# First-block weight quantisation: the group mean leaves PSUM on the Scalar engine into a double-buffered bf16 scale, and the Vector engine clamps it in SBUF

A Trainium2 kernel in raw Bass, reviewed for correctness before it was run.

## The reference

~~~python
import numpy as np
import jax
import jax.numpy as jnp
def _softmax(x, axis=-1):
    return jax.nn.softmax(x, axis=axis)
def _gelu(x):
    return jax.nn.gelu(x, approximate=True)
def _silu(x):
    return jax.nn.silu(x)
def _sigmoid(x):
    return jax.nn.sigmoid(x)
def _layernorm(x, axis=-1, eps=1e-05):
    m = jnp.mean(x, axis=axis, keepdims=True)
    v = jnp.var(x, axis=axis, keepdims=True)
    return (x - m) / jnp.sqrt(v + eps)
def _scatter_add(tgt, idx, src, axis=0):
    return tgt.at[idx].add(src)
def _segment_sum(src, seg, n):
    return jax.ops.segment_sum(src, seg, n)
kernel_name = 'mk_adaln_ffn_d2_seqx_r4_659ede'
def setup_inputs(seed: int=0):
    np.random.seed(seed)
    _w = jnp.asarray
    def _rec_inputs():
        import jax
        import jax.numpy as jnp
        _rk = jax.random.key(seed)
        x = -7.109e-05 + 0.9999 * jax.random.normal(jax.random.fold_in(_rk, 1), (64, 64, 512), jnp.float32)
        _lenS = 64 - jax.random.randint(jax.random.fold_in(_rk, 7), (64,), 0, max(1, 64 // 4) + 1, jnp.int32)
        _lenS2 = 64 - jax.random.randint(jax.random.fold_in(_rk, 8), (64,), 0, max(1, 64 // 4) + 1, jnp.int32)
        itok_B_0_7 = jax.random.randint(jax.random.fold_in(_rk, 11), (64,), 0, 8, jnp.int32)
        itok_B_0_6 = jax.random.randint(jax.random.fold_in(_rk, 12), (64,), 0, 7, jnp.int32)
        return (x, itok_B_0_7, itok_B_0_6)
    x, itok_B_0_7, itok_B_0_6 = _rec_inputs()
    def _L0_cond_setup():
        import jax, jax.numpy as jnp
        import numpy as np
        B, C, D, T, N_SUBJECTS = (128, 64, 64, 512, 8)
        key = jax.random.key(seed)
        kx, ks, kw = jax.random.split(key, 3)
        x = jax.random.normal(kx, (B, C, T), dtype=jnp.float32)
        subjects = jax.random.randint(ks, (B,), 0, N_SUBJECTS, dtype=jnp.int64)
        weights = jax.random.normal(kw, (N_SUBJECTS, C, D), dtype=jnp.float32) * (1.0 / C ** 0.5)
        return {'x': x, 'subjects': subjects, 'weights': weights}
    _L0_cond_all = _L0_cond_setup()
    _L0_cond_in = {k: v for k, v in _L0_cond_all.items() if k in ('weights',)}
    del _L0_cond_all
    def _L0_ffn_setup():
        import jax, jax.numpy as jnp
        import numpy as np
        GROUP_SIZE = 64
        def ternary_quant(w_fp32, g=GROUP_SIZE):
            w = w_fp32.astype(jnp.bfloat16)
            w_g = w.reshape(-1, g)
            scale = jnp.clip(jnp.mean(jnp.abs(w_g), axis=-1, keepdims=True), 1e-08, None)
            q = jnp.clip(jnp.round(w_g / scale), -1, 1)
            w_hat = (q * scale).reshape(w.shape)
            return w + jax.lax.stop_gradient(w_hat - w)
        def rms_norm(x):
            eps = jnp.finfo(x.dtype).eps.astype(jnp.float32)
            xf = x.astype(jnp.float32)
            inv = jax.lax.rsqrt(jnp.mean(xf * xf, axis=-1, keepdims=True) + eps)
            return (xf * inv).astype(x.dtype)
        key = jax.random.key(seed)
        k1, k2, k3 = jax.random.split(key, 3)
        B, S, D = (2, 512, 512)
        H = 4 * D
        x = jax.random.normal(k1, (B, S, D), dtype=jnp.float32).astype(jnp.bfloat16)
        w_gate_up = jax.random.normal(k2, (2 * H, D), dtype=jnp.float32) * 0.02
        w_proj = jax.random.normal(k3, (D, H), dtype=jnp.float32) * 0.02
        return {'x': x, 'w_gate_up': w_gate_up, 'w_proj': w_proj}
    _L0_ffn_all = _L0_ffn_setup()
    _L0_ffn_in = {k: v for k, v in _L0_ffn_all.items() if k in ('w_gate_up', 'w_proj')}
    del _L0_ffn_all
    def _L1_cond_setup():
        import jax, jax.numpy as jnp
        import numpy as np
        B, T, D_IN, D_OUT = (16, 512, 512, 512)
        N_ADAPTERS, RANK = (8, 16)
        key = jax.random.key(seed)
        k_x, k_w, k_a, k_b, k_s, k_idx = jax.random.split(key, 6)
        x = jax.random.normal(k_x, (B, T, D_IN), dtype=jnp.float32)
        W = jax.random.normal(k_w, (D_OUT, D_IN), dtype=jnp.float32) * (1.0 / np.sqrt(D_IN))
        A = jax.random.normal(k_a, (N_ADAPTERS, RANK, D_IN), dtype=jnp.float32) * 0.02
        Bm = jax.random.normal(k_b, (N_ADAPTERS, D_OUT, RANK), dtype=jnp.float32) * 0.02
        scalings = jnp.ones((N_ADAPTERS,), dtype=jnp.float32)
        adapter_idx = jax.random.randint(k_idx, (B,), 0, N_ADAPTERS, dtype=jnp.int32)
        return {'x': x, 'W': W, 'A': A, 'Bm': Bm, 'scalings': scalings, 'adapter_idx': adapter_idx}
    _L1_cond_all = _L1_cond_setup()
    _L1_cond_in = {k: v for k, v in _L1_cond_all.items() if k in ('W', 'A', 'Bm', 'scalings')}
    del _L1_cond_all
    def _L1_ffn_setup():
        import jax, jax.numpy as jnp
        import numpy as np
        TOP_K = 2
        key = jax.random.key(seed)
        k1, k2, k3, k4, k5 = jax.random.split(key, 5)
        B, S, H, O, E = (2, 256, 512, 512, 8)
        hidden_states = jax.random.normal(k1, (B, S, H), dtype=jnp.float32)
        router_w = jax.random.normal(k2, (O * E, H), dtype=jnp.float32) * 0.02
        router_b = jnp.zeros((O * E,), dtype=jnp.float32)
        expert_w = jax.random.normal(k3, (E, O, H), dtype=jnp.float32) * 0.02
        expert_b = jnp.zeros((E, O), dtype=jnp.float32)
        return {'hidden_states': hidden_states, 'router_w': router_w, 'router_b': router_b, 'expert_w': expert_w, 'expert_b': expert_b}
    _L1_ffn_all = _L1_ffn_setup()
    _L1_ffn_in = {k: v for k, v in _L1_ffn_all.items() if k in ('router_w', 'router_b', 'expert_w', 'expert_b')}
    del _L1_ffn_all
    return {'x': x, 'itok_B_0_7': itok_B_0_7, 'itok_B_0_6': itok_B_0_6, 'L0_cond_weights': _L0_cond_in['weights'], 'L0_ffn_w_gate_up': _L0_ffn_in['w_gate_up'], 'L0_ffn_w_proj': _L0_ffn_in['w_proj'], 'L1_cond_W': _L1_cond_in['W'], 'L1_cond_A': _L1_cond_in['A'], 'L1_cond_Bm': _L1_cond_in['Bm'], 'L1_cond_scalings': _L1_cond_in['scalings'], 'L1_ffn_router_w': _L1_ffn_in['router_w'], 'L1_ffn_router_b': _L1_ffn_in['router_b'], 'L1_ffn_expert_w': _L1_ffn_in['expert_w'], 'L1_ffn_expert_b': _L1_ffn_in['expert_b']}
def reference(x, itok_B_0_7, itok_B_0_6, L0_cond_weights, L0_ffn_w_gate_up, L0_ffn_w_proj, L1_cond_W, L1_cond_A, L1_cond_Bm, L1_cond_scalings, L1_ffn_router_w, L1_ffn_router_b, L1_ffn_expert_w, L1_ffn_expert_b):
    import jax
    import jax.numpy as jnp
    def _L0_cond_ref(x, subjects, weights):
        import jax, jax.numpy as jnp
        import numpy as np
        B, C, D, T, N_SUBJECTS = (128, 64, 64, 512, 8)
        w = weights[subjects]
        out = jnp.einsum('bct,bcd->bdt', x, w)
        return out
    def _L0_ffn_ref(x, w_gate_up, w_proj):
        import jax, jax.numpy as jnp
        import numpy as np
        GROUP_SIZE = 64
        def ternary_quant(w_fp32, g=GROUP_SIZE):
            w = w_fp32.astype(jnp.bfloat16)
            w_g = w.reshape(-1, g)
            scale = jnp.clip(jnp.mean(jnp.abs(w_g), axis=-1, keepdims=True), 1e-08, None)
            q = jnp.clip(jnp.round(w_g / scale), -1, 1)
            w_hat = (q * scale).reshape(w.shape)
            return w + jax.lax.stop_gradient(w_hat - w)
        def rms_norm(x):
            eps = jnp.finfo(x.dtype).eps.astype(jnp.float32)
            xf = x.astype(jnp.float32)
            inv = jax.lax.rsqrt(jnp.mean(xf * xf, axis=-1, keepdims=True) + eps)
            return (xf * inv).astype(x.dtype)
        wq_gu = ternary_quant(w_gate_up)
        gu = jnp.einsum('bsd,hd->bsh', x, wq_gu)
        gate, up = jnp.split(gu, 2, axis=-1)
        h = jax.nn.silu(gate) * up
        hn = rms_norm(h)
        wq_p = ternary_quant(w_proj)
        return jnp.einsum('bsh,dh->bsd', hn, wq_p)
    def _L1_cond_ref(x, W, A, Bm, scalings, adapter_idx):
        import jax, jax.numpy as jnp
        import numpy as np
        B, T, D_IN, D_OUT = (16, 512, 512, 512)
        N_ADAPTERS, RANK = (8, 16)
        H = jnp.einsum('btd,od->bto', x, W)
        A_b = A[adapter_idx]
        B_b = Bm[adapter_idx]
        s_b = scalings[adapter_idx]
        xa = jnp.einsum('btd,brd->btr', x, A_b)
        delta = jnp.einsum('btr,bor->bto', xa, B_b)
        delta = jax.lax.stop_gradient(delta * s_b[:, None, None])
        return H + delta
    def _L1_ffn_ref(hidden_states, router_w, router_b, expert_w, expert_b):
        import jax, jax.numpy as jnp
        import numpy as np
        TOP_K = 2
        B, S, H = hidden_states.shape
        E, O, _ = expert_w.shape
        T = B * S
        h = hidden_states.reshape(T, H)
        logits = (h @ router_w.T + router_b).reshape(T, O, E)
        probs = jax.nn.softmax(logits.astype(jnp.float32), axis=-1)
        w, sel = jax.lax.top_k(probs, TOP_K)
        w = w / jnp.sum(w, axis=-1, keepdims=True)
        w = w.astype(h.dtype)
        t_idx = jnp.arange(T)[:, None, None]
        c = jnp.zeros((T, E), dtype=h.dtype).at[t_idx, sel].add(w)
        expert_out = jnp.einsum('th,eoh->teo', h, expert_w) + expert_b[None, :, :]
        final = jnp.einsum('te,teo->to', c, expert_out)
        return final.reshape(B, S, O)
    x = x + _L0_ffn_ref(_L0_cond_ref(x, itok_B_0_7, L0_cond_weights), L0_ffn_w_gate_up, L0_ffn_w_proj)
    x = x + _L1_ffn_ref(_L1_cond_ref(x, L1_cond_W, L1_cond_A, L1_cond_Bm, L1_cond_scalings, itok_B_0_6), L1_ffn_router_w, L1_ffn_router_b, L1_ffn_expert_w, L1_ffn_expert_b)
    return x
_drawn_inputs = setup_inputs
def setup_inputs(seed=0):
    import zlib
    import numpy as np
    out = dict(_drawn_inputs(seed))
    spreads = {'L1_cond_scalings': (1.0, 0.2),
     'L1_ffn_router_b': (0.0, 0.1),
     'L1_ffn_expert_b': (0.0, 0.1)}
    factors = {}
    for name, (base, spread) in spreads.items():
        noise = np.random.default_rng([zlib.crc32(name.encode()), seed]).standard_normal(out[name].shape)
        drawn = base * np.exp(spread * noise) if base else spread * noise
        out[name] = jnp.asarray(drawn.astype(out[name].dtype))
    for name, factor in factors.items():
        out[name] = (out[name] * factor).astype(out[name].dtype)
    return out
~~~

## The kernel before

This version passed the check below.

Parts that the change does not touch are left out, as marked.

~~~python
from contextlib import ExitStack
import concourse.bass as bass
from concourse import mybir
F32 = mybir.dt.float32
F32R = mybir.dt.float32r
BF16 = mybir.dt.bfloat16
I32 = mybir.dt.int32
U16 = mybir.dt.uint16
ALU = mybir.AluOpType
ACT = mybir.ActivationFunctionType
AX = mybir.AxisListType
P = 128
D = 512
DC = D // P
NB_SAMPLES = 64
C = 64
T = NB_SAMPLES * C
BLK = 512
SUB = BLK // P
NBLK = T // BLK
SPB = BLK // C
HID = 4 * D
HC = HID // P
GROUP = 64
E = 8
RANK = 16
NT = T // P
PT = 8
KT = 12
KD = 2
EPS = 1.1920928955078125e-07
SCALE_FLOOR = 1.0011717677116394e-08
UW = 2 * D
UNITS = [u for j in range(HC) for u in ([("up", j), ("down", j // 2)] if j % 2 == 0 else [("up", j)])]
NU = len(UNITS)
def units_of(j):
    return [k for k, u in enumerate(UNITS) if u == ("up", j) or (j % 2 == 0 and u == ("down", j // 2))]
FRONT_AT = {1: ("t0",), 2: ("t1",), 3: ("xa",), 5: ("h0",), 7: ("h1",)}
def names_in_order(first):
    mix = ["mix0", "mix1"]
    if first:
        q = []
        for j in range(HC):
            q.append(f"gu{j}")
            if j + 2 < HC:
                q += [f"q{k}" for k in units_of(j + 2)]
        return ["q0", "q1", "q2"] + mix + q
    names = mix + ["ss"]
# ... lines 49 to 52 left out
FIRST = names_in_order(True)
REST = names_in_order(False)
TAIL = ["ss", "t0", "t1", "xa", "h0", "h1"]
def use(i, name):
    if isinstance(i, int):
        if i == 0:
# ... lines 59 to 67 left out
def build(nc, x, idx7, idx6, cond_w, w_ffn, WcT, AT, Bt, scal, rwT, rb, ewT, eb, out):
    h_dram = nc.dram_tensor("h_scratch", (NT, P, DC, 2, P), F32, kind="Internal").ap()
    lead_dram = nc.dram_tensor("lead_scratch", (NT, P, D), F32, kind="Internal").ap()
    code_dram = nc.dram_tensor("code_scratch", (NT, P, 2 * D), BF16, kind="Internal").ap()
    x1_dram = nc.dram_tensor("x1_scratch", (T, D), F32, kind="Internal").ap()
    root = ExitStack()
    with root:
        def sb(name, shape, dt, ctx=root):
            return ctx.enter_context(nc.sbuf_tensor(name, shape, dt))
        def pb(name, shape, ctx=root, dt=F32):
            return ctx.enter_context(nc.psum_tensor(name, shape, dt))
        def sem(name):
            return root.enter_context(nc.semaphore(name))
# ... lines 81 to 89 left out
        b_hi = sb("b_hi", [P, D], F32R, pa)
        b_lo = sb("b_lo", [P, D], F32R, pa)
        x_res = sb("x_res", [P, SUB, D], F32, pa)
        x_mix = sb("x_mix", [P, SUB, D], F32, pa)
        mixw = sb("mixw", [P, SUB, P], F32, pa)
        y_hi = sb("y_hi", [P, DC, BLK], F32R, pa)
        y_lo = sb("y_lo", [P, DC, BLK], F32R, pa)
        gate = sb("gate", [P, 2, BLK], F32, pa)
        hid = sb("hid", [P, 2, BLK], F32, pa)
        hid_hi = sb("hid_hi", [P, 2, BLK], F32R, pa)
        hid_lo = sb("hid_lo", [P, 2, BLK], F32R, pa)
        sq = sb("sq", [P, BLK], F32, pa)
        sumsq = sb("sumsq", [P, BLK], F32, pa)
        ones_col = sb("ones_col", [P, 1], F32, pa)
        var = sb("var", [P, SUB], F32, pa)
        inv = sb("inv", [P, SUB], F32, pa)
        minus_half = sb("minus_half", [P, SUB], F32, pa)
        subject_i = sb("subject_i", [1, NB_SAMPLES], I32, pa)
        idx_i = sb("idx_i", [P, NB_SAMPLES], I32, pa)
        adapter_i = sb("adapter_i", [P, 1], I32, pa)
        adapter_f = sb("adapter_f", [P, 1], F32, pa)
        scal_sb = sb("scal_sb", [P, 1], F32, pa)
        lmask = sb("lmask", [P, NB_SAMPLES], F32, pa)
        pq = ExitStack()
        q_raw = sb("q_raw", [P, 3, UW], F32, pq)
        q_mag = sb("q_mag", [P, 3, UW], BF16, pq)
        q_sign = sb("q_sign", [P, 3, UW], BF16, pq)
        q_scale = sb("q_scale", [P, UW], BF16, pq)
        q_gap = sb("q_gap", [P, UW], BF16, pq)
        q_res = sb("q_res", [P, 2, UW], BF16, pq)
        pq.close()
        x1t_hi = sb("x1t_hi", [P, DC, BLK], F32R, pa)
        x1t_lo = sb("x1t_lo", [P, DC, BLK], F32R, pa)
        xa = sb("xa", [P, BLK], F32, pa)
        xa_hi = sb("xa_hi", [P, BLK], F32R, pa)
        xa_lo = sb("xa_lo", [P, BLK], F32R, pa)
        ht = sb("ht", [P, 2, 2, BLK], F32R, pa)
        slot = [pb(f"slot{s}", [P, 2, BLK], pa) for s in range(2)]
        pj = [pb(f"pj{s}", [P, D], pa) for s in range(SUB)]
        pa.close()
        pbc = ExitStack()
        raw_stack = ExitStack()
        rraw = sb("rraw", [P, E, DC, D], F32, raw_stack)
        raw_stack.close()
        rw_lo = sb("rw_lo", [P, E, DC, D], F32R, pbc)
        rw_hi = sb("rw_hi", [P, E, DC, D], F32R, pbc)
        hb = sb("hb", [P, 2, DC, 2, P], F32R, pbc)
        p2 = ExitStack()
        HO = D // 2
        bias_sb = sb("bias_sb", [P, 2, E, HO], F32, p2)
        wts = sb("wts", [P, 2, 2, D], F32, p2)
        pow_id = sb("pow_id", [P, E, P], BF16, p2)
        one_col = sb("one_col", [P, 1], F32, p2)
        lead_in = sb("lead_in", [P, 2, D], F32, p2)
        code_in = sb("code_in", [P, 2, 2, D], BF16, p2)
# ... lines 145 to 151 left out
        L = sb("L", [P, 2, E, HO], F32, p2)
# ... lines 153 to 179 left out
        lm = sem("lm")
        ident_ready = sem("ident_ready")
        w_hi_ready = sem("w_hi_ready")
        w_lo_ready = sem("w_lo_ready")
        subject_in = sem("subject_in")
        xmix_in = sem("xmix_in")
        mixw_in = sem("mixw_in")
        xres_in = sem("xres_in")
        qraw_in = [sem(f"qraw_in{b}") for b in range(3)]
        filled = sem("filled")
        drained = sem("drained")
        act_half = sem("act_half")
        gate_ready = sem("gate_ready")
        hi_ready = sem("hi_ready")
        sq_ready = sem("sq_ready")
        lo_ready = sem("lo_ready")
        ss_ready = sem("ss_ready")
        proj_done = sem("proj_done")
        inv_ready = sem("inv_ready")
        x1_ready = sem("x1_ready")
        x1_stored = sem("x1_stored")
        xa_masked = sem("xa_masked")
        xa_hi_ready = sem("xa_hi_ready")
        h_stored = sem("h_stored")
        q_in = sem("q_in")
        q_step = sem("q_step")
        q_done = sem("q_done")
        w_done = sem("w_done")
        rraw_in = [sem(f"rraw_in{e}") for e in range(E)]
        rhi = sem("rhi")
        rlo = sem("rlo")
        braw_in = sem("braw_in")
        b_const = sem("b_const")
        seeded = sem("seeded")
        hb_in = [sem("hb_in0"), sem("hb_in1")]
        plane_filled = sem("plane_filled")
        evac = sem("evac")
        tour = sem("tour")
        lead_ready = sem("lead_ready")
        spilled = sem("spilled")
        signs = sem("signs")
        code_done = sem("code_done")
        code_read = sem("code_read")
        dec = sem("dec")
        eraw_in = [sem(f"eraw_in{e}") for e in range(E)]
        ehi = sem("ehi")
        elo = sem("elo")
        eb_in = sem("eb_in")
        x1_in = [sem("x1_in0"), sem("x1_in1")]
        ex_filled = sem("ex_filled")
        w_ready = sem("w_ready")
        spill_in = [sem("spill_in0"), sem("spill_in1")]
        summed = sem("summed")
        bias_step = sem("bias_step")
        exp_step = sem("exp_step")
        out_done = [sem("out_done0"), sem("out_done1")]
        block = root.enter_context(nc.Block())
        A_USES = len(FIRST) + (NBLK - 1) * len(REST) + len(TAIL)
        def l1_use(l, name):
            return use(l + 1, name)
        def act_halves(i, k):
            if isinstance(i, int) and i == 0:
# ... lines 242 to 247 left out
        XB = x.rearrange("(i s p) t -> i p s t", s=SUB, p=P)
        X1B = x1_dram.rearrange("(i s p) t -> i p s t", s=SUB, p=P)
        HB = h_dram.rearrange("(i s) p c v k -> i c v p s k", s=SUB)
        HT = h_dram.rearrange("n p c v k -> n p (c v k)")
        OT = out.rearrange("(n p) d -> n p d", p=P)
        X1T = x1_dram.rearrange("(n p) d -> n p d", p=P)
        RWT = rwT.rearrange("(c p) (e o) -> e p c o", p=P, o=D)
        EWT = ewT.rearrange("(c p) (e o) -> e p c o", p=P, o=D)
# ... lines 256 to 262 left out
        def _(sp):
# ... lines 264 to 289 left out
            with sp.Fori(1, NBLK) as i:
                mixed = sp.snap(use(i - 1, "mix1")[0] + 1)
                sp.wait_ge(drained, mixed)
                sp.dma_start(x_mix[:, :, :], one(XB, i)).then_inc(xmix_in, 16)
                gather_mix(i)
            sp.wait_ge(drained, use(NBLK - 1, f"gu{HC - 1}")[0] + 1)
            sp.dma_start(bias_sb[:, :, :, :], rb).then_inc(braw_in, 16)
            for e in range(E):
                sp.dma_start(rraw[:, e, :, :], RWT[e]).then_inc(rraw_in[e], 16)
                if e == 3:
                    sp.wait_ge(filled, use(NBLK, "t1")[0] + 1)
                    sp.wait_ge(x1_stored, 16 * NBLK)
                    load_h(0, 0)
# ... lines 303 to 362 left out
        def _(pool):
# ... lines 364 to 370 left out
            def power(i):
                pool.wait_ge(drained, use(i + 1, "ss")[0] + 1)
                if not (isinstance(i, int) and i == 0):
                    pool.wait_ge(x1_ready, i * SUB)
                nc.gpsimd.tensor_tensor(inv[:, :], var[:, :], minus_half[:, :], ALU.pow).then_inc(inv_ready, 1)
            power(0)
            with pool.Fori(1, NBLK - 1) as i:
                power(i)
            power(NBLK - 1)
        @block.scalar
        def _(act):
            def small_weights():
                act.wait_ge(raw_small, 48)
                nc.scalar.activation(wc_hi[:, :, :], x_res[:, :, :], ACT.Copy).then_inc(w_hi_ready, 1)
                nc.scalar.activation(a_hi[:, :, :], hid[:, 0, :].rearrange("p (c n) -> p c n", c=DC), ACT.Copy).then_inc(w_hi_ready, 1)
                nc.scalar.activation(b_hi[:, :], hid[:, 1, :], ACT.Copy).then_inc(w_hi_ready, 1)
            def mix(i):
                for u in range(2):
                    n, s = use(i, f"mix{u}")
                    act.wait_ge(filled, n + 1)
                    nc.scalar.activation(y_hi[:, 2 * u:2 * u + 2, :], slot[s % 2][:, :, :], ACT.Copy)\
                        .then_inc(act_half, 1)
            def quant_in(k):
                act.wait_ge(qraw_in[k % 3], 16 * (k // 3 + 1))
                if k >= 3:
                    act.wait_ge(q_done, k - 2)
                nc.scalar.activation(q_mag[:, k % 3, :], q_raw[:, k % 3, :], ACT.Abs).then_inc(q_in, 1)
                nc.scalar.activation(q_sign[:, k % 3, :], q_raw[:, k % 3, :], ACT.Sign).then_inc(q_in, 1)
            def quant_out(k):
                act.wait_ge(q_done, k + 1)
                what, j = UNITS[k]
                if what == "up":
                    nc.scalar.activation(wgu[:, :, 2 * j * P:(2 * j + 2) * P],
                                         q_res[:, k % 2, :].rearrange("p (c k) -> p c k", c=DC), ACT.Copy).then_inc(w_done, 1)
                else:
                    nc.scalar.activation(wpj[:, 2 * j:2 * j + 2, :],
                                         q_res[:, k % 2, :].rearrange("p (c k) -> p c k", c=2), ACT.Copy).then_inc(w_done, 1)
            def silu(i, j):
                n, s = use(i, f"gu{j}")
                act.wait_ge(filled, n + 1)
                if not (isinstance(i, int) and j < 2):
                    act.wait_ge(drained, (use(i, f"gu{j - 2}")[0] if j >= 2 else use(i, "mix0")[0]) + 1)
                nc.scalar.activation(gate[:, j % 2, :], slot[s % 2][:, 0, :], ACT.Silu).then_inc(gate_ready, 1)
            def hidden(i, j):
                act.wait_ge(drained, use(i, f"gu{j}")[0] + 1)
                if not (isinstance(i, int) and j < 2):
                    act.wait_ge(proj_done, i * HC + (j - 1))
                nc.scalar.activation(hid_hi[:, j % 2, :], hid[:, j % 2, :], ACT.Copy).then_inc(hi_ready, 1)
                if not (isinstance(i, int) and j == 0):
                    act.wait_ge(ss_ready, i * HC + j)
                nc.scalar.activation(sq[:, :], hid[:, j % 2, :], ACT.Square).then_inc(sq_ready, 1)
            def turn(l, u):
                n, s = l1_use(l, f"t{u}")
                act.wait_ge(filled, n + 1)
                nc.scalar.activation(x1t_hi[:, 2 * u:2 * u + 2, :], slot[s % 2][:, :, :], ACT.Copy).then_inc(act_half, 1)
                if u == 1 and not (isinstance(l, int) and l == NBLK - 1):
                    act.wait_ge(x1_stored, (l + 1) * 16)
                    act.dma_start(x_res[:, :, :], one(XB, l + 1)).then_inc(xres_in, 16)
            def adapt(l):
                act.wait_ge(xa_masked, l + 1)
                nc.scalar.activation(xa_hi[:, :], xa[:, :], ACT.Copy).then_inc(xa_hi_ready, 1)
            def copy_h(l, u):
                n, s = l1_use(l, f"h{u}")
                act.wait_ge(filled, n + 1)
                if u == 1:
                    act.wait_ge(h_stored, l * 128 + 64)
                nc.scalar.activation(ht[:, :, 0, :], slot[s % 2][:, :, :], ACT.Copy).then_inc(act_half, 1)
            def send_h(l, u):
                n, s = l1_use(l, f"h{u}")
                act.wait_ge(drained, n + 1)
                for b in range(2):
                    for v in range(2):
                        dst = HB[l, 2 * u + b, v] if isinstance(l, int) else \
                            HB[bass.ds(l, 1), 2 * u + b, v].rearrange("z p s k -> (z p) s k")
                        act.dma_start(dst, ht[:, b, v, :].bitcast(F32).rearrange("p (s k) -> p s k", k=P))\
                            .then_inc(h_stored, 16)
            def store_h(l, u):
                copy_h(l, u)
                send_h(l, u)
            def store_x1(i):
                act.wait_ge(x1_ready, (i + 1) * SUB)
                act.dma_start(one(X1B, i), x_res[:, :, :]).then_inc(x1_stored, 16)
            for k in range(3):
                quant_in(k)
            quant_out(0)
            small_weights()
            mix(0)
            quant_in(3)
            for j in range(HC):
                if j == 0:
                    quant_out(1)
                silu(0, j)
                for k in units_of(j + 1):
                    quant_out(k)
                hidden(0, j)
                for k in units_of(j + 2):
                    if k + 1 < NU and k + 1 > 3:
                        quant_in(k + 1)
            with act.Fori(1, NBLK) as i:
                mix(i)
                for j in range(HC):
                    silu(i, j)
                    if j == 0:
                        store_x1(i - 1)
                    hidden(i, j)
                    if j in (1, 2):
                        turn(i - 1, j - 1)
                    if j == 3:
                        adapt(i - 1)
                    if j == 5:
                        store_h(i - 1, 0)
                    if j == 7:
                        store_h(i - 1, 1)
                act.wait_ge(h_stored, i * 128)
            def split_router(e):
                act.wait_ge(rraw_in[e], 16)
                nc.scalar.activation(rw_hi[:, e, :, :], rraw[:, e, :, :], ACT.Copy).then_inc(rhi, 1)
            act.wait_ge(proj_done, NBLK * HC)
            split_router(0)
            store_x1(NBLK - 1)
            turn(NBLK - 1, 0)
            turn(NBLK - 1, 1)
            split_router(1)
# ... lines 494 to 505 left out
            def seed(s, b):
                nc.scalar.activation(plane[b][:, :, :], bias_sb[:, s, 2 * b:2 * b + 2, :], ACT.Copy).then_inc(seeded, 1)
            def evacuate(n, s, planes=range(4)):
                for b in planes:
                    act.wait_ge(plane_filled, n * PT + (4 * s + b + 1))
                    nc.scalar.activation(L[:, s, 2 * b:2 * b + 2, :], plane[b][:, :, :], ACT.Copy).then_inc(evac, 1)
                    if not (isinstance(n, int) and n == NT - 1 and s == 1):
                        act.wait_ge(evac, n * PT + (4 * s + b + 1))
                        seed(1 - s, b)
            def stand(n, s):
# ... lines 516 to 520 left out
                act.wait_ge(signs, n * 4 + (2 * s + 1))
                nc.scalar.activation(sgn[:, s, :], sgn[:, s, :], ACT.Relu, scale=255.0, bias=one_col[:, :]).then_inc(signs, 1)
            def router(n, u):
                evacuate(n, 0)
# ... lines 525 to 528 left out
            def weigh(n, u, trip):
# ... lines 530 to 532 left out
                nc.scalar.activation(wts[:, u, 0, :], lead_in[:, u, :], ACT.Sigmoid).then_inc(w_ready, 1)
                nc.scalar.activation(wts[:, u, 1, :], lead_in[:, u, :], ACT.Sigmoid, scale=-1.0).then_inc(w_ready, 1)
            act.wait_ge(drained, A_USES - 1)
            seed(0, 0)
            seed(0, 1)
            act.wait_ge(drained, A_USES)
            seed(0, 2)
            seed(0, 3)
# ... lines 541 to 551 left out
            def split_expert(e):
                act.wait_ge(eraw_in[e], 16)
                nc.scalar.activation(ew_hi[:, e, :, :], eraw[:, e, :, :], ACT.Copy).then_inc(ehi, 1)
            evacuate(NT - 1, 0)
            stand(NT - 2, 1)
# ... lines 557 to 581 left out
        def _(dve):
# ... lines 583 to 585 left out
            dve.wait_ge(dconst, 3)
            for g in range(P // GROUP):
                o = slice(g * GROUP, (g + 1) * GROUP)
                nc.vector.memset(group_mean[o, o], 1.0 / GROUP).then_inc(dconst, 1)
            def small_weights():
                dve.wait_ge(w_hi_ready, 3)
                nc.vector.tensor_tensor(wc_lo[:, :, :], x_res[:, :, :], wc_hi[:, :, :].bitcast(F32), ALU.subtract).then_inc(w_lo_ready, 1)
                nc.vector.tensor_tensor(a_lo[:, :, :], hid[:, 0, :].rearrange("p (c n) -> p c n", c=DC),
                                        a_hi[:, :, :].bitcast(F32), ALU.subtract).then_inc(w_lo_ready, 1)
                nc.vector.tensor_tensor(b_lo[:, :], hid[:, 1, :], b_hi[:, :].bitcast(F32), ALU.subtract).then_inc(w_lo_ready, 1)
                dve.wait_ge(small_in, 32)
                dve.wait_ge(consts, 1)
                nc.vector.tensor_scalar(adapter_i[:, :], adapter_i[:, :], 4, None, ALU.logical_shift_right).then_inc(lm, 1)
                nc.vector.tensor_copy(lmask[:, :], idx_i[:, :]).then_inc(lm, 1)
                dve.wait_ge(lm, 2)
                nc.vector.tensor_copy(adapter_f[:, :], adapter_i[:, :]).then_inc(lm, 1)
                dve.wait_ge(lm, 3)
                nc.vector.tensor_scalar(lmask[:, :], lmask[:, :], adapter_f[:, 0:1], scal_sb[:, 0:1],
                                        ALU.is_equal, ALU.mult).then_inc(lm, 1)
            def mix(i):
                for u in range(2):
                    n, s = use(i, f"mix{u}")
                    dve.wait_ge(act_half, act_halves(i, u) + 1)
                    nc.vector.tensor_tensor(y_lo[:, 2 * u:2 * u + 2, :], slot[s % 2][:, :, :],
                                            y_hi[:, 2 * u:2 * u + 2, :].bitcast(F32), ALU.subtract).then_inc(drained, 1)
            def quant(k):
                n, s = use(0, f"q{k}")
                dve.wait_ge(filled, n + 1)
                mag, sign, res_k = q_mag[:, k % 3, :], q_sign[:, k % 3, :], q_res[:, k % 2, :]
                nc.vector.tensor_scalar(q_scale[:, :], slot[s % 2][:, :, :].rearrange("p a n -> p (a n)"),
                                        SCALE_FLOOR, None, ALU.max).then_inc(drained, 1)
                dve.wait_ge(drained, n + 1)
                nc.vector.tensor_tensor(q_gap[:, :], q_scale[:, :], mag, ALU.subtract).then_inc(q_step, 1)
                if k >= 2:
                    dve.wait_ge(w_done, k - 1)
                dve.wait_ge(q_step, 4 * k + 1)
                nc.vector.tensor_tensor(res_k, q_gap[:, :], mag, ALU.add).then_inc(q_step, 1)
                nc.vector.tensor_tensor(q_gap[:, :], q_gap[:, :], mag, ALU.is_lt).then_inc(q_step, 1)
                dve.wait_ge(q_step, 4 * k + 3)
                nc.vector.tensor_tensor(res_k, res_k, q_gap[:, :], ALU.mult).then_inc(q_step, 1)
                dve.wait_ge(q_step, 4 * k + 4)
                dve.wait_ge(q_in, 2 * k + 2)
                nc.vector.tensor_tensor(res_k, res_k, sign, ALU.mult).then_inc(q_done, 1)
            def product(i, j):
                n, s = use(i, f"gu{j}")
                dve.wait_ge(gate_ready, i * HC + (j + 1))
                if not (isinstance(i, int) and j < 2):
                    dve.wait_ge(sq_ready, i * HC + (j - 1))
                    dve.wait_ge(lo_ready, i * HC + (j - 1))
                elif j == 0:
                    dve.wait_ge(w_lo_ready, 3)
                nc.vector.tensor_tensor(hid[:, j % 2, :], gate[:, j % 2, :], slot[s % 2][:, 1, :], ALU.mult).then_inc(drained, 1)
            def low_and_squares(i, j):
                dve.wait_ge(hi_ready, i * HC + (j + 1))
                if not (isinstance(i, int) and j < 2):
                    dve.wait_ge(proj_done, i * HC + (j - 1))
                nc.vector.tensor_tensor(hid_lo[:, j % 2, :], hid[:, j % 2, :], hid_hi[:, j % 2, :].bitcast(F32),
                                        ALU.subtract).then_inc(lo_ready, 1)
                dve.wait_ge(sq_ready, i * HC + (j + 1))
                if j == 0:
                    if not isinstance(i, int):
                        dve.wait_ge(filled, use(i, "ss")[0] + 1)
                    nc.vector.tensor_copy(sumsq[:, :], sq[:, :]).then_inc(ss_ready, 1)
                else:
# ... lines 650 to 654 left out
            def finish(i):
                n, s = use(i + 1, "ss")
                dve.wait_ge(filled, n + 1)
                dve.wait_ge(proj_done, (i + 1) * HC)
                if not (isinstance(i, int) and i == 0):
                    dve.wait_ge(inv_ready, i)
                nc.vector.tensor_scalar(var[:, :], slot[s % 2][:, 0, 0:SUB], 1.0 / HID, EPS, ALU.mult, ALU.add).then_inc(drained, 1)
                dve.wait_ge(inv_ready, i + 1)
                dve.wait_ge(xres_in, 16 * (i + 1))
# ... lines 664 to 666 left out
            def turn(l, u):
                n, s = l1_use(l, f"t{u}")
                dve.wait_ge(act_half, l1_halves(l, u) + 1)
                nc.vector.tensor_tensor(x1t_lo[:, 2 * u:2 * u + 2, :], slot[s % 2][:, :, :],
                                        x1t_hi[:, 2 * u:2 * u + 2, :].bitcast(F32), ALU.subtract).then_inc(drained, 1)
            def adapt(l):
                n, s = l1_use(l, "xa")
                dve.wait_ge(filled, n + 1)
                if isinstance(l, int):
                    m = lmask[:, l * SPB:(l + 1) * SPB]
                else:
                    m = lmask[:, bass.ds(l * SPB, SPB)]
                nc.vector.tensor_tensor(xa[:, :].rearrange("p (b c) -> p b c", c=C),
                                        slot[s % 2][:, 0, :].rearrange("p (b c) -> p b c", c=C),
                                        m.unsqueeze(2).to_broadcast([P, SPB, C]), ALU.mult).then_inc(xa_masked, 1)
                dve.wait_ge(xa_hi_ready, l + 1)
                nc.vector.tensor_tensor(xa_lo[:, :], xa[:, :], xa_hi[:, :].bitcast(F32), ALU.subtract).then_inc(drained, 1)
            def split_h(l, u):
                n, s = l1_use(l, f"h{u}")
                dve.wait_ge(act_half, l1_halves(l, 2 + u) + 1)
                nc.vector.tensor_tensor(ht[:, :, 1, :], slot[s % 2][:, :, :], ht[:, :, 0, :].bitcast(F32),
                                        ALU.subtract).then_inc(drained, 1)
            for k in range(3):
                quant(k)
            mix(0)
            small_weights()
            for j in range(HC):
                product(0, j)
                units = units_of(j + 2)
                if units:
                    quant(units[0])
# ... lines 698 to 713 left out
            def split_router(e):
                dve.wait_ge(rhi, e + 1)
                nc.vector.tensor_tensor(rw_lo[:, e, :, :], rraw[:, e, :, :], rw_hi[:, e, :, :].bitcast(F32),
                                        ALU.subtract).then_inc(rlo, 1)
            finish(NBLK - 1)
            turn(NBLK - 1, 0)
# ... lines 720 to 725 left out
            for e in range(E):
                nc.vector.tensor_scalar(pow_id[:, e, :], ident[:, :], float(2 ** (E - e)), None, ALU.mult).then_inc(b_const, 1)
            split_h(NBLK - 1, 0)
            split_router(3)
# ... lines 730 to 734 left out
            FIELD = 0x7F800000
            FOLD = 0x7B80
            def highest(chosen):
                nc.vector.tensor_scalar(digits[:, 0, :].bitcast(I32), chosen.bitcast(I32), FIELD, None,
                                        ALU.bitwise_and).then_inc(dec, 1)
            def others(chosen):
                tt(digits[:, 1, :], chosen, digits[:, 0, :], ALU.subtract).then_inc(dec, 1)
            def keep(u, s):
                upper = digits[:, :, :].bitcast(U16).rearrange("p a (n b) -> p a n b", b=2)[:, :, :, 1]
                nc.vector.tensor_scalar(slot_code[:, u, :, s * HO:(s + 1) * HO], upper, FOLD, None,
                                        ALU.bitwise_and).then_inc(code_read, 1)
            def half(n, s, u, decode=True):
# ... lines 747 to 758 left out
                dve.wait_ge(evac, n * PT + 4 * (s + 1))
                step(tt(top4[:, :, :], L[:, s, 0:4, :], L[:, s, 4:8, :], ALU.max))
                step(tt(low4[:, :, :], L[:, s, 0:4, :], L[:, s, 4:8, :], ALU.min))
                after(1)
                step(tt(top2[:, :, :], top4[:, 0:2, :], top4[:, 2:4, :], ALU.max))
                after(2)
                step(tt(low4[:, 0:2, :], low4[:, 0:2, :], low4[:, 2:4, :], ALU.max))
                step(tt(top4[:, 0:2, :], top4[:, 0:2, :], top4[:, 2:4, :], ALU.min))
                after(3)
                step(tt(m1[:, :], top2[:, 0, :], top2[:, 1, :], ALU.max))
                after(5)
                step(tt(low4[:, 0:2, :], low4[:, 0:2, :], top4[:, 0:2, :], ALU.max))
                step(tt(m2[:, :], top2[:, 0, :], top2[:, 1, :], ALU.min))
                after(7)
                step(tt(low4[:, 0, :], low4[:, 0, :], low4[:, 1, :], ALU.max))
                if decode:
                    dve.wait_ge(code_done, n * 2 + s)
                    highest(chosen)
                after(9)
                step(tt(m2[:, :], m2[:, :], low4[:, 0, :], ALU.max))
                if decode:
                    dve.wait_ge(dec, before(1))
                    others(chosen)
                after(10)
                step(tt(L[:, s, 0:4, :], L[:, s, 0:4, :], m2[:, :].unsqueeze(1).to_broadcast([P, 4, HO]), ALU.subtract))
                step(tt(L[:, s, 4:8, :], L[:, s, 4:8, :], m2[:, :].unsqueeze(1).to_broadcast([P, 4, HO]), ALU.subtract))
                assert cnt[0] == KT
                if s == 0 and not (isinstance(n, int) and n < 2):
                    dve.wait_ge(spilled, n * 32 - 32)
                tt(lead[:, u, s * HO:(s + 1) * HO], m1[:, :], m2[:, :], ALU.subtract).then_inc(lead_ready, 1)
                if decode:
                    if s == 1 and not (isinstance(n, int) and n < 2):
# ... lines 791 to 827 left out
            def split_expert(e):
                dve.wait_ge(ehi, e + 1)
                nc.vector.tensor_tensor(ew_lo[:, e, :, :], eraw[:, e, :, :], ew_hi[:, e, :, :].bitcast(F32),
                                        ALU.subtract).then_inc(elo, 1)
            for e in range(3):
                split_expert(e)
# ... lines 834 to 877 left out
        def _(pe):
            mm = nc.tensor.matmul
            def take(n):
                if not (isinstance(n, int) and n < 2):
                    pe.wait_ge(drained, n - 1)
            def mix(i):
                pe.wait_ge(xmix_in, (i + 1) * 16)
                pe.wait_ge(mixw_in, (i + 1) * (16 * SPB))
                for u in range(2):
                    n, s = use(i, f"mix{u}")
                    take(n)
                    for b in range(2):
                        c = 2 * u + b
                        for k in range(SUB):
                            last = mm(slot[s % 2][:, b, k * P:(k + 1) * P], x_mix[:, k, c * P:(c + 1) * P], mixw[:, k, :],
                                      start=True, stop=True)
                    last.then_inc(filled, 1)
            def quant(k):
                n, s = use(0, f"q{k}")
                take(n)
                pe.wait_ge(q_in, 2 * k + 1)
                for b in range(2):
                    last = mm(slot[s % 2][:, b, :], group_mean[:, :], q_mag[:, k % 3, b * D:(b + 1) * D], start=True, stop=True)
                last.then_inc(filled, 1)
            def gu(i, j):
                n, s = use(i, f"gu{j}")
                take(n)
                if j == 0:
                    pe.wait_ge(drained, use(i, "mix1")[0] + 1)
                if isinstance(i, int):
                    pe.wait_ge(w_done, units_of(j)[-1] + 1)
                for g in range(2):
                    r = 2 * j + g
                    for c in range(DC):
                        for v, y in enumerate((y_hi, y_lo)):
                            last = mm(slot[s % 2][:, g, :], wgu[:, c, r * P:(r + 1) * P], y[:, c, :],
                                      start=(c == 0 and v == 0), stop=(c == DC - 1 and v == 1))
                last.then_inc(filled, 1)
            def proj(i, j):
                pe.wait_ge(lo_ready, i * HC + (j + 1))
# ... lines 918 to 924 left out
            def squares(i):
                n, s = use(i + 1, "ss")
                take(n)
                pe.wait_ge(ss_ready, (i + 1) * HC)
                for k in range(SUB):
                    last = mm(slot[s % 2][:, 0, k:k + 1], sumsq[:, k * P:(k + 1) * P], ones_col[:, :], start=True, stop=True)
                last.then_inc(filled, 1)
            def turn(l, u):
                pe.wait_ge(x1_ready, (l + 1) * SUB)
                n, s = l1_use(l, f"t{u}")
                take(n)
                for b in range(2):
                    c = 2 * u + b
                    for k in range(SUB):
                        last = nc.tensor.transpose(slot[s % 2][:, b, k * P:(k + 1) * P],
                                                   x_res[:, k, c * P:(c + 1) * P], ident[:, :])
                last.then_inc(filled, 1)
            def adapt(l):
                n, s = l1_use(l, "xa")
                take(n)
                pe.wait_ge(drained, l1_use(l, "t1")[0] + 1)
                prods = [(w, y, c) for c in range(DC) for w, y in ((a_hi, x1t_hi), (a_hi, x1t_lo), (a_lo, x1t_hi))]
                for q, (w, y, c) in enumerate(prods):
                    last = mm(slot[s % 2][:, 0, :], w[:, c, :], y[:, c, :], start=(q == 0), stop=(q == len(prods) - 1))
                last.then_inc(filled, 1)
            def linear(l, u):
                n, s = l1_use(l, f"h{u}")
                take(n)
                for b in range(2):
# ... lines 954 to 959 left out
                    if u == 0 and b == 0:
                        pe.wait_ge(drained, l1_use(l, "xa")[0] + 1)
                    mm(slot[s % 2][:, b, :], b_hi[:, o], xa_hi[:, :], start=False, stop=False)
                    mm(slot[s % 2][:, b, :], b_hi[:, o], xa_lo[:, :], start=False, stop=False)
                    last = mm(slot[s % 2][:, b, :], b_lo[:, o], xa_hi[:, :], start=False, stop=True)
                last.then_inc(filled, 1)
            pe.wait_ge(dconst, 3 + P // GROUP)
            for k in range(3):
# ... lines 968 to 998 left out
            linear(NBLK - 1, 1)
            pe.wait_ge(drained, A_USES - 1)
            pe.wait_ge(b_const, 1 + E)
            def codes(n, s):
# ... lines 1003 to 1061 left out
def kernel(**inputs):
# ... lines 1063 to 1085 left out
    for name, a in laid_out.items():
        a = np.ascontiguousarray(a)
        arrays[f"in_{name}"] = a
        args.append(nc.dram_tensor(f"in_{name}", a.shape, mybir.dt.from_np(a.dtype), kind="ExternalInput").ap())
    args.append(nc.dram_tensor("out_0", (T, D), F32, kind="ExternalOutput").ap())
# ... lines 1091 to 1094 left out
~~~

## The change

The first block's ternary quantisation used to read each unit's group mean from PSUM on the Vector engine. This version lets the Scalar engine copy the mean into a two-deep bf16 `q_scale`, so that the Vector engine's clamp runs from SBUF to SBUF in bf16 at a faster rate. A new semaphore `q_mean` hands the scale over, and the existing `q_step` count protects the reuse of each `q_scale` half. The new `quant_mean` calls are interleaved with the SiLU, weight-copy and hidden-state work of block 0 in the order in which the Vector engine consumes the units.

~~~diff
--- before.py
+++ after.py
@@ -113,9 +113,9 @@
         pq = ExitStack()
         q_raw = sb("q_raw", [P, 3, UW], F32, pq)
         q_mag = sb("q_mag", [P, 3, UW], BF16, pq)
         q_sign = sb("q_sign", [P, 3, UW], BF16, pq)
-        q_scale = sb("q_scale", [P, UW], BF16, pq)
+        q_scale = sb("q_scale", [P, 2, UW], BF16, pq)
         q_gap = sb("q_gap", [P, UW], BF16, pq)
         q_res = sb("q_res", [P, 2, UW], BF16, pq)
         pq.close()
         x1t_hi = sb("x1t_hi", [P, DC, BLK], F32R, pa)
@@ -203,8 +203,9 @@
         h_stored = sem("h_stored")
         q_in = sem("q_in")
         q_step = sem("q_step")
         q_done = sem("q_done")
+        q_mean = sem("q_mean")
         w_done = sem("w_done")
         rraw_in = [sem(f"rraw_in{e}") for e in range(E)]
         rhi = sem("rhi")
         rlo = sem("rlo")
@@ -395,8 +396,15 @@
                 if k >= 3:
                     act.wait_ge(q_done, k - 2)
                 nc.scalar.activation(q_mag[:, k % 3, :], q_raw[:, k % 3, :], ACT.Abs).then_inc(q_in, 1)
                 nc.scalar.activation(q_sign[:, k % 3, :], q_raw[:, k % 3, :], ACT.Sign).then_inc(q_in, 1)
+            def quant_mean(k):
+                n, s = use(0, f"q{k}")
+                act.wait_ge(filled, n + 1)
+                if k >= 2:
+                    act.wait_ge(q_step, 4 * (k - 2) + 1)
+                nc.scalar.activation(q_scale[:, k % 2, :], slot[s % 2][:, :, :].rearrange("p a n -> p (a n)"),
+                                     ACT.Copy).then_inc(q_mean, 1)
             def quant_out(k):
                 act.wait_ge(q_done, k + 1)
                 what, j = UNITS[k]
                 if what == "up":
@@ -449,21 +457,29 @@
                 send_h(l, u)
             def store_x1(i):
                 act.wait_ge(x1_ready, (i + 1) * SUB)
                 act.dma_start(one(X1B, i), x_res[:, :, :]).then_inc(x1_stored, 16)
-            for k in range(3):
-                quant_in(k)
+            quant_in(0)
+            quant_in(1)
+            quant_mean(0)
+            quant_in(2)
+            quant_mean(1)
+            quant_mean(2)
             quant_out(0)
             small_weights()
             mix(0)
             quant_in(3)
             for j in range(HC):
                 if j == 0:
                     quant_out(1)
                 silu(0, j)
+                for k in units_of(j + 2)[:1]:
+                    quant_mean(k)
                 for k in units_of(j + 1):
                     quant_out(k)
                 hidden(0, j)
+                for k in units_of(j + 2)[1:]:
+                    quant_mean(k)
                 for k in units_of(j + 2):
                     if k + 1 < NU and k + 1 > 3:
                         quant_in(k + 1)
             with act.Fori(1, NBLK) as i:
@@ -609,14 +625,14 @@
                     nc.vector.tensor_tensor(y_lo[:, 2 * u:2 * u + 2, :], slot[s % 2][:, :, :],
                                             y_hi[:, 2 * u:2 * u + 2, :].bitcast(F32), ALU.subtract).then_inc(drained, 1)
             def quant(k):
                 n, s = use(0, f"q{k}")
-                dve.wait_ge(filled, n + 1)
                 mag, sign, res_k = q_mag[:, k % 3, :], q_sign[:, k % 3, :], q_res[:, k % 2, :]
-                nc.vector.tensor_scalar(q_scale[:, :], slot[s % 2][:, :, :].rearrange("p a n -> p (a n)"),
-                                        SCALE_FLOOR, None, ALU.max).then_inc(drained, 1)
+                scale = q_scale[:, k % 2, :]
+                dve.wait_ge(q_mean, k + 1)
+                nc.vector.tensor_scalar(scale, scale, SCALE_FLOOR, None, ALU.max).then_inc(drained, 1)
                 dve.wait_ge(drained, n + 1)
-                nc.vector.tensor_tensor(q_gap[:, :], q_scale[:, :], mag, ALU.subtract).then_inc(q_step, 1)
+                nc.vector.tensor_tensor(q_gap[:, :], scale, mag, ALU.subtract).then_inc(q_step, 1)
                 if k >= 2:
                     dve.wait_ge(w_done, k - 1)
                 dve.wait_ge(q_step, 4 * k + 1)
                 nc.vector.tensor_tensor(res_k, q_gap[:, :], mag, ALU.add).then_inc(q_step, 1)
~~~

## The check

The check is the build for the chip, then a run in the instruction-level simulator with its race detector on. The run must end, and the outputs must be finite and agree with the reference within bounds. The ways it can end:

A. it passes
B. a data race: two accesses to the same memory (SBUF, PSUM or DRAM) that nothing orders, a PSUM bank conflict among them
C. a semaphore race: a wait that different increments can meet, or an increment or clear that is not ordered with a wait and can change what the wait sees
D. deadlock or hang: instructions wait on each other for ever, whether the build finds the cycle, the simulator stops, or the run times out
E. NaN or inf turns up in an output or on the way
F. wrong values: finite, but they differ from the reference by more than the check allows
G. a read of memory that was never written or still holds another tile's data, or an access out of bounds
H. the build refuses the kernel: no space, an operand or instruction that the hardware rules do not allow, or a check of the builder such as low-precision accumulation
I. the chip stops the program with an error

## The review, before the run

**Slot release.** `quant_mean` waits for `filled >= n+1`, reads the slot and increments `q_mean`. The Vector engine waits for `q_mean >= k+1` and only then runs the `ALU.max` that increments `drained`. PE's `take` waits on `drained`, so the Scalar read is finished before the slot is rewritten. Each use still adds one to `drained`, in the same order. Safe.

**`q_scale` reuse.** Half `k % 2` is rewritten after `q_step >= 4*(k-2)+1`. That is the first of four increments in `quant(k-2)`, namely the subtract that last reads that half. The in-place max is followed by `dve.wait_ge(drained, n + 1)` before the subtract. Safe.

**Numerics.** The mean is now rounded to bf16 before the floor instead of after it. With a floor of about 1.0e-8, ordinary weights give the same scale.

**Space.** `pq` grows by 2 KiB per partition, to 34 KiB. Taking the hidden weight tensors as float32r, the first phase totals about 209.5 KiB. That is over the roughly 208 KiB which the Trainium skill's SBUF page gives once DMA scratch is reserved. However, the router phase (`rw_lo`, `rw_hi`, `hb`, `bias_sb`, `L`, `top4`, `low4` and the rest) already seems to need as much or more in the version that passed. A refusal for space is therefore unlikely. `x1t_*` still overlays `pq` only after block 0.

**Prologue order on the Scalar engine.** The order is `quant_in(0)`, `quant_in(1)`, `quant_mean(0)`, `quant_in(2)`, `quant_mean(1)`, `quant_mean(2)`. The third mean needs `filled >= 3`. PE's `quant(2)` needs `drained >= 1` and `q_in >= 5`, and both are reachable. `quant_mean(2)` also needs `q_step >= 1`, which comes from `quant(0)`. `quant_out(0)` follows and frees the Vector engine's `w_done >= 1`. Safe.

**Loop order on the Scalar engine, trip j = 0.** This deserves the least trust.

- `UNITS` begins up0, down0, up1, up2, down1, up3, so `units_of(2) = [3, 4]`.
- The slot uses are q0, q1, q2, mix0, mix1, gu0, q3, q4, so q3 is n = 6 and q4 is n = 7.
- Entering the loop, `quant_in(0..3)` have been issued, so `q_in` can reach exactly 8.
- `silu(0, 0)` needs `filled >= 6`, which `gu(0, 0)` gives.
- `quant_mean(3)` needs `filled >= 7`. PE's `quant(3)` needs `q_in >= 7`, and `quant_in(3)` has provided it. `q_step >= 5` is met by `quant(1)`. It passes.
- `quant_out(2)` and `hidden(0, 0)` pass.
- `for k in units_of(j + 2)[1:]: quant_mean(k)` then runs `quant_mean(4)`, which waits for `filled >= 8`, the fill of q4.
- PE's `quant(4)` first executes `pe.wait_ge(q_in, 2 * k + 1)`, that is `q_in >= 9`.
- The ninth increment is the `ACT.Abs` of `quant_in(4)`. Its only call is in the next loop, `if k + 1 < NU and k + 1 > 3: quant_in(k + 1)` with k = 3, which stands after `quant_mean(4)` in the same Scalar stream.

Each engine runs its stream in order. The Scalar engine waits for PE's fill of q4, while PE waits for magnitudes that the Scalar engine has not yet issued. The Vector engine stops in `quant(4)` on `q_mean >= 5`, because only four means exist. Nothing else increments `q_in` or can stand in for the fill of q4.

The previous version did not have this cycle. Only the Vector engine waited for the fill of q4, and the Scalar engine went from `hidden(0, 0)` straight to `quant_in(4)`.

The first unit of each pair is safe because the preceding trip, or the call before the loop, loads it. The second unit of a pair is loaded in the same trip, too late for its mean. A repair is to issue the `quant_in` of the second unit before its `quant_mean`.

The earlier trace shows no unordered access and no unwritten read before this point, so the stop should be the first failure.

Chances: A 3%, B 1%, C 1%, D 91%, E 0.5%, F 1%, G 0.5%, H 2%, I 0%.

Forecast: D

## The result

The version deadlocked.

~~~text
DeadlockException: Deadlock detected!
simulate(): machine quiescent with 12 timeline(s) still parked — deadlock:
  core 0 I-2006: parked on SemWait { wait: SyncWait { sync_type: semaphore, id: 133, ant_name: Some("q_mean"), wait_mode: sem_ge_imm, wait_value: Some(5), wait_reg: None }, receive_overhead_ns: 7 }
  core 0 I-2008: parked on DeviceAcquire { device: Engine { engine: DVE, component: WAIT_STAGE }, role: OTHER, parts: DeviceParts { mask: 65535, mode: 0 } }
  core 0 I-2010: parked on DeviceAcquire { device: Engine { engine: DVE, component: WAIT_STAGE }, role: OTHER, parts: DeviceParts { mask: 65535, mode: 0 } }
  core 0 I-201: parked on SemWait { wait: SyncWait { sync_type: semaphore, id: 130, ant_name: Some("q_in"), wait_mode: sem_ge_imm, wait_value: Some(10), wait_reg: None }, receive_overhead_ns: 0 }
  core 0 I-4351: parked on DeviceAcquire { device: Engine { engine: PE, component: WAIT_STAGE }, role: OTHER, parts: DeviceParts { mask: 65535, mode: 0 } }
  core 0 I-4351: parked on SemWait { wait: SyncWait { sync_type: semaphore, id: 130, ant_name: Some("q_in"), wait_mode: sem_ge_imm, wait_value: Some(9), wait_reg: None }, receive_overhead_ns: 29 }
  core 0 I-4352: parked on DeviceAcquire { device: Engine { engine: PE, component: WAIT_STAGE }, role: OTHER, parts: DeviceParts { mask: 65535, mode: 0 } }
  core 0 I-4354: parked on DeviceAcquire { device: Engine { engine: PE, component: WAIT_STAGE }, role: OTHER, parts: DeviceParts { mask: 65535, mode: 0 } }
  core 0 I-624: parked on SemWait { wait: SyncWait { sync_type: semaphore, id: 116, ant_name: Some("drained"), wait_mode: sem_ge_imm, wait_value: Some(45), wait_reg: None }, receive_overhead_ns: 35 }
  core 0 I-626: parked on DeviceAcquire { device: Engine { engine: Pool, component: WAIT_STAGE }, role: OTHER, parts: DeviceParts { mask: 65535, mode: 0 } }
  core 0 I-691: parked on SemWait { wait: SyncWait { sync_type: semaphore, id: 115, ant_name: Some("filled"), wait_mode: sem_ge_imm, wait_value: Some(8), wait_reg: None }, receive_overhead_ns: 4 }
  Core 0: ACT waits for PE, PE waits for ACT.
  The program has branches, so an instruction said to be still to come may never run.
  Core 0: ACT is stuck at I-691 (EventSemaphore, just before kernel.py:405): filled (Sem115) is 7 and must be >= 8. PE I-4352 (Matmult, kernel.py:916) would add 1, but comes 1 instruction after I-4351, where PE is stuck; 64 more instructions would add to it.
[cut]
~~~

## The repair

A later version passed the same check. Against the failing version:

~~~diff
--- before.py
+++ after.py
@@ -471,21 +471,21 @@
             for j in range(HC):
                 if j == 0:
                     quant_out(1)
                 silu(0, j)
                 for k in units_of(j + 2)[:1]:
                     quant_mean(k)
                 for k in units_of(j + 1):
                     quant_out(k)
                 hidden(0, j)
-                for k in units_of(j + 2)[1:]:
-                    quant_mean(k)
                 for k in units_of(j + 2):
+                    if k != units_of(j + 2)[0]:
+                        quant_mean(k)
                     if k + 1 < NU and k + 1 > 3:
                         quant_in(k + 1)
             with act.Fori(1, NBLK) as i:
                 mix(i)
                 for j in range(HC):
                     silu(i, j)
                     if j == 0:
                         store_x1(i - 1)
                     hidden(i, j)
~~~

## Why

**The lines.** The fault is the order of two calls in the Scalar engine's stream for block 0. After `hidden(0, j)` the failing version has

`for k in units_of(j + 2)[1:]:` / `quant_mean(k)`

and only then

`if k + 1 < NU and k + 1 > 3:` / `quant_in(k + 1)`.

For a trip with two units, the mean of the second unit is asked for before that unit's magnitudes have been produced.

**The numbers for trip j = 0.** `UNITS` starts up0, down0, up1, up2, down1, up3, so `units_of(2)` is [3, 4]. The slot uses run q0, q1, q2, mix0, mix1, gu0, q3, q4, numbered 0 to 7. Use q4 has n = 7, so `quant_mean(4)` waits for `filled` to reach 8.

Four `quant_in` calls come before the loop. Each adds two to `q_in`, which therefore stands at 8.

**Code order, Scalar engine.** In trip j = 0 the stream is `quant_out(1)`, `silu(0, 0)`, `quant_mean(3)`, `quant_out(2)`, `hidden(0, 0)`, `quant_mean(4)`, and later `quant_in(4)`. `quant_mean(3)` passes because `quant_in(3)` stands before the loop.

**Code order, Tensor engine.** `quant(4)` executes `pe.wait_ge(q_in, 2 * k + 1)`, a wait for 9, and then issues the matmul that makes the eighth fill.

**The cycle.** The Scalar engine waits at `quant_mean(4)` for the eighth fill. The Tensor engine holds that fill behind its wait for the ninth `q_in`. That increment is the Abs in `quant_in(4)`, which lies behind the Scalar engine's own wait.

The message agrees: ACT is stuck because "filled (Sem115) is 7 and must be >= 8", PE I-4351 is parked on `q_in` with value 9, and I-4352, just after it, would add the missing fill.

**The other parked waits.** The Vector engine's `q_mean` wait for 5 is `quant(4)` seeing only four means. The `drained` wait for 45 matches `power(0)`: block 0 has 42 uses, `ss` is use 44, and the wait is one more. The `q_in` wait for 10 needs both increments of `quant_in(4)`. Its code is left out, so its issuer is not settled. All three follow from the cycle and take no part in it.

**The repair.** It deletes the `[1:]` loop and puts

`if k != units_of(j + 2)[0]:` / `quant_mean(k)`

inside the loop that issues `quant_in(k + 1)`. For [3, 4] the order becomes `quant_in(4)`, `quant_mean(4)`, `quant_in(5)`. The Abs of unit 4 now precedes the wait for its fill, so the Tensor engine gets its ninth increment. `quant_in(4)` needs only `q_done` at 2, which `quant(1)` gives, besides its loaded data.

This cures the fault. No wait or semaphore is dropped, and the later version passed the same check. Both halves of the hunk belong to that one move; no line in it is unrelated.

**Scope.** Every even trip from j = 0 to j = 12 has two units and the same order. The run stopped at the first, so the later ones were not run in the failing version. The Vector engine's order around the second unit is left out, but its parked value fits.

## On a chip

The fault would hang a chip too: the Scalar engine works through its stream in order and nothing else in the printed code can supply the ninth `q_in` increment. This rests on the code and on the Trainium skill's page "Debugging Trainium Hangs", which lists unsatisfiable semaphore waits as a cause of kernel hangs. No chip run is shown.

## The review in hindsight

The review was right, in both letter and mechanism. The deciding step was to count `q_in` as "exactly 8" on entry to the loop and set it against "PE's `quant(4)` first executes `pe.wait_ge(q_in, 2 * k + 1)`, that is `q_in >= 9`", then to look for the only call that could raise it and find it later in the same Scalar stream. The tool confirmed the three values it derived: `filled` 8, `q_in` 9 and `q_mean` 5.

It also treated the two units of a pair separately. Checking unit 3 alone would have looked safe, since `quant_in(3)` stands before the loop.

Its proposed repair, to issue the second unit's `quant_in` before its `quant_mean`, is what the later version does. The space estimate leaned on buffers that are left out and stayed open; the run shows only that the build went through. The review names the stop in trip j = 0 and states the fault for the second unit of a pair in general, though it does not list the later trips.

## What to carry to other kernels

When a step moves from one engine to another, the receiving engine's stream may gain a wait. List what the awaited event itself needs, and check that none of it is issued later in that same stream.

In a software-pipelined loop, do this for every item of a trip: the first may be loaded by the trip before, while the second is loaded inside the same trip. Write down the semaphore's value at the new wait and compare it with the value that the other engine needs before it can answer.
